# A change to a kernel

A Trainium2 kernel in Tile for eight cores. Each change is traced through the code before it is run; then its result is given, and at the end why.

## The inputs

From the reference program:

~~~python
kernel_name = 'mk_adaln_d1_jaxref_r8_6d157e'
~~~

The reference program's inputs, by name, type and shape, before any split over the cores:

~~~text
L0_attn_x: bfloat16 [2, 1024, 128]
L0_attn_Wk: bfloat16 [128, 128]
L0_attn_Wq: bfloat16 [128, 128]
L0_attn_Wv: bfloat16 [128, 128]
L0_attn_Wo: bfloat16 [128, 128]
L0_attn_bo: bfloat16 [128]
L0_attn_kln_w: bfloat16 [8]
L0_attn_kln_b: bfloat16 [8]
L0_attn_qln_w: bfloat16 [8]
L0_attn_qln_b: bfloat16 [8]
L0_ffn_router_w: bfloat16 [128, 8]
L0_ffn_w1: bfloat16 [8, 128, 512]
L0_ffn_b1: bfloat16 [8, 512]
L0_ffn_w2: bfloat16 [8, 512, 128]
L0_ffn_b2: bfloat16 [8, 128]
L0_c: bfloat16 [2, 128]
L0_wmod: bfloat16 [128, 768]
~~~

## The kernel

This version passes the check below.

~~~python
import numpy as np
import ml_dtypes
import concourse.bass as bass
import concourse.tile as tile
from concourse import mybir
from concourse.kernels.custom_comms.mesh import tile_mesh_allgather_device
F32 = mybir.dt.float32
BF = mybir.dt.bfloat16
U32 = mybir.dt.uint32
ACT = mybir.ActivationFunctionType
OP = mybir.AluOpType
AX = mybir.AxisListType
ENG = mybir.EngineType
GROUPS = [list(range(8))]
P = 128
EPS = 1e-5
ACT_EXPERTS = ((7,), (0, 2, 4))
def input_shard_spec():
    return {
        "L0_attn_x": ("core_a", None, None),
        "L0_c": ("core_a", None),
    }
def _const_table():
    p = np.arange(P)
    ident = np.eye(P)
    cen = ident - (p[:, None] // 8 == p[None, :] // 8) / 8.0
    blk8 = (p[:, None] // 8 == p[None, :] // 8) / 8.0
    strict = (p[:, None] < p[None, :]) * 1.0
    hm = (p[:, None] // 8 == np.arange(16)[None, :]) * 1.0
    io = np.broadcast_to(np.arange(8.0)[None, :], (P, 8))
    sel = np.array([[0.0 if q % 8 in s else 1.0 for s in ACT_EXPERTS] for q in p])
    return np.concatenate([ident, cen, blk8, strict, hm, io, sel], 1).astype(ml_dtypes.bfloat16)
def _core_table():
    out = np.zeros((8, P, 56))
    k = np.arange(P)
    m = np.arange(32)
    for pid in range(8):
        b, j = pid // 4, pid % 4
        out[pid, :, :32] = np.where(k[:, None] <= 4 * m[None, :] + j, 3.0e38, 0.0)
        for r in range(8):
            rb, rj = r // 4, r % 4
            out[pid, :, 32 + r] = rb == b
            out[pid, :, 40 + r] = rb == b and rj <= j
            out[pid, :, 48 + r] = rb < b
    return out.astype(ml_dtypes.bfloat16)
def kernel(tc: tile.TileContext, ins: dict, outs: list) -> None:
    nc = tc.nc
    x = ins["L0_attn_x"]
    out = outs[0]
    pid = nc.partition_id()
    j = pid % 4
    ctab = nc.inline_tensor(_const_table(), name="ctab")
    ptab = nc.inline_tensor(_core_table(), name="ptab")
    with (
        tc.tile_pool(name="cst", bufs=1) as cst,
        tc.tile_pool(name="wk", bufs=2) as wk,
        tc.tile_pool(name="pp", bufs=4) as pp,
        tc.tile_pool(name="sc", bufs=2, space=bass.MemoryType.PSUM) as scp,
        tc.tile_pool(name="nd", bufs=1, space=bass.MemoryType.PSUM) as ndp,
        tc.tile_pool(name="yp", bufs=1, space=bass.MemoryType.PSUM) as ypp,
        tc.tile_pool(name="mm", bufs=2, space=bass.MemoryType.PSUM) as mmp,
    ):
        xa = cst.tile([P, 8, P], BF, name="xa")
        x3 = x[0].rearrange("(k p) d -> p k d", p=P)
        cT = cst.tile([P, 1], BF, name="cT")
        ct = cst.tile([P, 4 * P + 26], BF, name="ct")
        wmod = cst.tile([P, 6 * P], BF, name="wmod")
        wkq = cst.tile([P, 2, P], BF, name="wkq")
        wv = cst.tile([P, P], BF, name="wv")
        nc.sync.dma_start(xa[:, 0:2, :], x3[:, 0:2, :])
        nc.scalar.dma_start(xa[:, 2:4, :], x3[:, 2:4, :])
        nc.scalar.dma_start(cT[:], ins["L0_c"][:, :].rearrange("a d -> d a"))
        nc.sync.dma_start(ct[:], ctab[:, :])
        nc.sync.dma_start(wmod[:, 0 : 2 * P], ins["L0_wmod"][:, 0 : 2 * P])
        nc.sync.dma_start(wkq[:, 0, :], ins["L0_attn_Wk"][:, :])
        nc.sync.dma_start(wkq[:, 1, :], ins["L0_attn_Wq"][:, :])
        nc.sync.dma_start(xa[:, 4:8, :], x3[:, 4:8, :])
        nc.sync.dma_start(wv[:], ins["L0_attn_Wv"][:, :])
        nc.sync.dma_start(wmod[:, 2 * P : 6 * P], ins["L0_wmod"][:, 2 * P : 6 * P])
        ident = ct[:, 0:P]
        cen = ct[:, P : 2 * P]
        blk8 = ct[:, 2 * P : 3 * P]
        strict = ct[:, 3 * P : 4 * P]
        hmask = ct[:, 4 * P : 4 * P + 16]
        eidx = ct[:, 4 * P + 16 : 4 * P + 24]
        esel = ct[0:8, 4 * P + 24 : 4 * P + 26]
        lnw = cst.tile([P, 4], BF, name="lnw")
        for i, n in enumerate(["L0_attn_kln_w", "L0_attn_qln_w", "L0_attn_qln_b"]):
            src = ins[n][:]
            nc.gpsimd.dma_start(
                lnw[:, i : i + 1],
                bass.AP(tensor=src.tensor, offset=src.offset, ap=[[0, 16], [1, 8], [1, 1]]),
            )
        pt = cst.tile([P, 56], BF, name="pt")
        nc.sync.dma_start(pt[:], ptab[bass.ds(pid, 1), :, :].rearrange("a p f -> (a p) f"))
        cmask = pt[:, 0:32]
        wo = cst.tile([P, P], BF, name="wo")
        nc.sync.dma_start(wo[:], ins["L0_attn_Wo"][:, :])
        bo = cst.tile([P, P], BF, name="bo")
        nc.sync.dma_start(bo[:], ins["L0_attn_bo"][:].partition_broadcast(P))
        xq = cst.tile([P, 2, P], BF, name="xq")
        nc.sync.dma_start(
            xq[:].unsqueeze(2),
            x[0].rearrange("(q p j) d -> p q j d", q=2, j=4)[:, :, bass.ds(j, 1), :],
        )
        rw = cst.tile([P, 8], BF, name="rw")
        nc.sync.dma_start(rw[:], ins["L0_ffn_router_w"][:, :])
        b1n = cst.tile([8, 512], BF, name="b1n")
        nc.sync.dma_start(b1n[:], ins["L0_ffn_b1"][:, :])
        b2t = cst.tile([8, P], BF, name="b2t")
        nc.sync.dma_start(b2t[:], ins["L0_ffn_b2"][:, :])
        w1 = cst.tile([P, 8, 512], BF, name="w1")
        w2 = cst.tile([P, 8, 4, P], BF, name="w2")
        for e in range(0, 8, 2):
            nc.sync.dma_start(w1[:, e : e + 2, :], ins["L0_ffn_w1"][e : e + 2].rearrange("e d f -> d e f"))
            nc.sync.dma_start(
                w2[:, e : e + 2], ins["L0_ffn_w2"][e : e + 2].rearrange("e (p t) d -> p e t d", t=4)
            )
        w1v = w1[:].rearrange("p e (f t) -> p e t f", t=4)
        order = tc.manual_schedule(engines={ENG.PE, ENG.Activation, ENG.DVE, ENG.Pool})
        order.__enter__()
        nc.scalar.preload_act_table_set("natural_log_exp_and_others")
        wz = cst.tile([P, 512], BF, name="wz")
        nc.vector.memset(wz[:], 0.0)
        def warm(k, n=512):
            wp = ypp.tile([P, 512], F32, tag="yp", name="wp")
            for _ in range(k):
                nc.tensor.matmul(wp[:, 0:n], wz[:, 0:P], wz[:, 0:n], start=True, stop=True)
        epsc = cst.tile([P, 1], F32, name="epsc")
        nc.vector.memset(epsc[:], EPS)
        c01 = cst.tile([P, 2, 2], F32, name="c01")
        nc.vector.memset(c01[:, :, 0:1], 0.0)
        nc.vector.memset(c01[:, :, 1:2], 1.0)
        vx = cst.tile([P, 8, 16, 9], BF, name="vx")
        nc.vector.memset(vx[:, :, :, 8:9], 1.0)
        pbd = cst.tile([P, 3, 2, 8, P], BF, name="pbd")
        for i in range(3):
            nc.vector.memset(pbd[:, i, :, :, 0 : 32 * (i + 1)], 0.0)
        ones = cst.tile([P, P], BF, name="ones")
        nc.gpsimd.memset(ones[:], 1.0)
        hmx = cst.tile([P, 16, P], BF, name="hmx")
        for hh in range(2):
            nc.gpsimd.tensor_copy(
                hmx[:, 8 * hh : 8 * hh + 8], hmask[:, 8 * hh : 8 * hh + 8].unsqueeze(2).to_broadcast([P, 8, P])
            )
        qsc = cst.tile([P, 2], F32, name="qsc")
        kws = wk.tile([P, 1], F32, name="kws")
        nc.gpsimd.tensor_scalar(kws[:], lnw[:, 0:1], 8.0 ** -0.5, None, OP.mult)
        nc.gpsimd.tensor_tensor(qsc[:], lnw[:, 1:3], kws[:].to_broadcast([P, 2]), OP.mult)
        es = cst.tile([8, 2], F32, name="es")
        idf = cst.tile([P, P], F32, name="idf")
        nc.gpsimd.tensor_copy(es[:], esel)
        nc.gpsimd.tensor_copy(idf[:], ident)
        st = wk.tile([P, 8, 6], F32, name="st")
        mv = wk.tile([P, 8, 2], F32, name="mv")
        rs = wk.tile([P, 8], F32, name="rs")
        xn = cst.tile([P, 8, P], BF, name="xn")
        hT = cst.tile([P, 8, P], BF, name="hT")
        def ln_stats(hf):
            for kt in range(4 * hf, 4 * hf + 4):
                nc.vector.bn_stats(st[:, kt, :], xa[:, kt, :])
            for kt in range(4 * hf, 4 * hf + 4):
                nc.vector.bn_aggr(mv[:, kt, :], st[:, kt, :])
        def ln_rs(hf):
            ks = slice(4 * hf, 4 * hf + 4)
            nc.scalar.activation(rs[:, ks], mv[:, ks, 1], ACT.Ln, bias=epsc[:])
            nc.scalar.activation(rs[:, ks], rs[:, ks], ACT.Exp, scale=-0.5)
        def ln_xn(eng, kt):
            eng.tensor_scalar(
                xn[:, kt, :], xa[:, kt, :], mv[:, kt, 0:1], rs[:, kt : kt + 1], OP.subtract, OP.mult
            )
        def ln_tp(kt, tp):
            nc.tensor.transpose(tp[:, kt % 4, :], xn[:, kt, :], ident)
        def ln_h(k0, k1, tp):
            nc.vector.tensor_scalar(
                hT[:, k0:k1, :], tp[:, k0 % 4 : k0 % 4 + k1 - k0, :], mc[:, 1:2], mc[:, 0:1], OP.mult, OP.add
            )
        se = wk.tile([P, 1], F32, name="se")
        sil = cst.tile([P, 1], BF, name="sil")
        mc = cst.tile([P, 4], F32, name="mc")
        def modulation(g):
            modc = mmp.tile([P, 2], F32, tag="mm", name="modc")
            for n in range(2):
                i = 3 * g + n
                nc.tensor.matmul(modc[:, n : n + 1], wmod[:, i * P : (i + 1) * P], sil[:], start=True, stop=True)
            nc.vector.tensor_tensor(mc[:, 2 * g : 2 * g + 2], modc[:], c01[:, 0, :], OP.add)
        gg = cst.tile([P, 2, P], F32, name="gg")
        wog = cst.tile([P, P], BF, name="wog")
        xqg = cst.tile([P, 2, P], F32, name="xqg")
        silb = cst.tile([P, P], BF, name="silb")
        grow = {}
        def gates_mm(g):
            grow[g] = mmp.tile([P, P], F32, tag="mm", name="modr")
            nc.tensor.matmul(grow[g][:], silb[:], wmod[:, (2 + 3 * g) * P : (3 + 3 * g) * P], start=True, stop=True)
        def gates(g):
            mr = wk.tile([P, P], F32, name="mr")
            nc.vector.tensor_copy(mr[:], grow[g][:])
            sg = wk.tile([P, P], F32, name="sg")
            ab = wk.tile([P, P], F32, name="ab")
            nc.gpsimd.tensor_scalar(sg[:], mr[:], 0.0, 2.0, OP.is_ge, OP.mult)
            nc.gpsimd.tensor_scalar(sg[:], sg[:], -1.0, None, OP.add)
            nc.gpsimd.tensor_tensor(ab[:], sg[:], mr[:], OP.mult)
            nc.gpsimd.tensor_scalar(ab[:], ab[:], 0.25, None, OP.max)
            nc.gpsimd.tensor_tensor(gg[:, g, :], sg[:], ab[:], OP.mult)
            if g == 0:
                nc.gpsimd.tensor_tensor(wog[:], wo[:], gg[:, 0, :], OP.mult)
                bog = wk.tile([P, P], F32, name="bog")
                nc.gpsimd.tensor_tensor(bog[:], bo[:], gg[:, 0, :], OP.mult)
                for qt in range(2):
                    nc.gpsimd.tensor_tensor(xqg[:, qt, :], xq[:, qt, :], bog[:], OP.add)
        wT = cst.tile([P, 2, P], BF, name="wT")
        wc = cst.tile([P, 2, P], BF, name="wc")
        kT = cst.tile([P, 8, P], BF, name="kT")
        qp = cst.tile([P, 2, P], BF, name="qp")
        qm = cst.tile([P, 2, 16, P], BF, name="qm")
        hTj = hT[:].rearrange("p k (m j) -> p k m j", j=4)
        class KProj:
            def __init__(self, k0, k1, pool, tag):
                self.k0, self.k1, self.n = k0, k1, (k1 - k0) * P
                self.pool, self.tag = pool, tag
            def mm(self):
                self.ps = self.pool.tile([P, 2, self.n], F32, tag=self.tag, name="kps")
                nc.tensor.matmul(
                    self.ps[:, 0, :],
                    wc[:, 0, :],
                    hT[:, self.k0 : self.k1, :].rearrange("p a b -> p (a b)"),
                    start=True,
                    stop=True,
                )
            def sq(self):
                self.sqt = wk.tile([P, self.n], BF, tag="sq", name="sq")
                nc.scalar.activation(self.sqt[:], self.ps[:, 0, :], ACT.Square)
            def var(self):
                nc.tensor.matmul(self.ps[:, 1, :], blk8, self.sqt[:], start=True, stop=True)
            def ln(self):
                self.rk = wk.tile([P, self.n], F32, tag="rk", name="rk")
                nc.scalar.activation(self.rk[:], self.ps[:, 1, :], ACT.Ln, bias=epsc[:])
            def exp(self):
                nc.scalar.activation(self.rk[:], self.rk[:], ACT.Exp, scale=-0.5)
            def mul(self):
                nc.vector.tensor_tensor(
                    kT[:, self.k0 : self.k1, :].rearrange("p a b -> p (a b)"), self.ps[:, 0, :], self.rk[:], OP.mult
                )
        class QProj(KProj):
            def __init__(self, qt):
                KProj.__init__(self, 0, 1, mmp, "mm")
                self.qt = qt
            def mm(self):
                self.ps = mmp.tile([P, 2, P], F32, tag="mm", name="qps")
                nc.tensor.matmul(
                    self.ps[:, 0, :].rearrange("p (a b c) -> p a b c", b=32, c=1),
                    wc[:, 1, :],
                    hTj[:, 4 * self.qt : 4 * self.qt + 4, :, bass.ds(j, 1)],
                    start=True,
                    stop=True,
                )
            def mul(self):
                self.qh = wk.tile([P, P], F32, name="qh")
                nc.vector.tensor_tensor(self.qh[:], self.ps[:, 0, :], self.rk[:], OP.mult)
            def aff(self):
                nc.vector.tensor_scalar(qp[:, self.qt, :], self.qh[:], qsc[:, 0:1], qsc[:, 1:2], OP.mult, OP.add)
        def mask_q(qt, h0, h1, eng=nc.vector):
            eng.tensor_tensor(
                qm[:, qt, h0:h1, :],
                qp[:, qt, :].unsqueeze(1).to_broadcast([P, h1 - h0, P]),
                hmx[:, h0:h1, :],
                OP.mult,
            )
        class VProj:
            def __init__(self, hf):
                self.hf = hf
            def mm(self):
                pool, tag = (scp, "sc") if self.hf == 0 else (ypp, "yp")
                self.ps = pool.tile([P, 4, P], F32, tag=tag, name="vps")
                for kt in range(4):
                    nc.tensor.matmul(self.ps[:, kt, :], hT[:, 4 * self.hf + kt, :], wv[:], start=True, stop=True)
            def ev(self, act):
                k = 4 * self.hf
                o = vx[:, k : k + 4, :, 0:8].rearrange("p k h i -> p (k h) i")
                i = self.ps[:].rearrange("p k (h i) -> p (k h) i", i=8)
                if act:
                    nc.scalar.activation(o, i, ACT.Copy)
                else:
                    nc.vector.tensor_copy(o, i)
        nd = ndp.tile([P, 2, 16, 9], F32, name="nd")
        units = [(qt, hh, kt) for qt in range(2) for hh in range(2) for kt in range(4 * qt + 4)]
        spt = {}
        ppt = {}
        def scores(u, c):
            qt, hh, kt = units[u]
            m0 = max(0, 32 * (kt - 4 * qt))
            if u == 0:
                spt[u, c] = (
                    mmp.tile([P, 4, P], F32, tag="mm", name="s0")
                    if c == 0
                    else ypp.tile([P, 4, P], F32, tag="yp", name="s0")
                )[:]
            elif c == 0:
                s = scp.tile([P, 8, P], F32, tag="sc", name="s")
                spt[u, 0], spt[u, 1] = s[:, 0:4], s[:, 4:8]
                spt[u] = s
            nc.tensor.matmul(
                spt[u, c][:, :, m0:P],
                kT[:, kt, :],
                qm[:, qt, 8 * hh + 4 * c : 8 * hh + 4 * c + 4, m0:P],
                start=True,
                stop=True,
            )
        def expo(u):
            qt, hh, kt = units[u]
            i = kt - 4 * qt
            m0 = max(0, 32 * i)
            if i <= 0:
                pb = pp.tile([P, 8, P], BF, tag="pb", name="pb")[:]
            else:
                pb = pbd[:, i - 1, hh]
            if u == 0:
                for c in range(2):
                    nc.scalar.activation(pb[:, 4 * c : 4 * c + 4, :], spt[u, c], ACT.Exp)
            else:
                nc.scalar.activation(pb[:, :, m0:P], spt.pop(u)[:, :, m0:P], ACT.Exp)
            ppt[u] = pb
        def causal(u):
            qt, hh, kt = units[u]
            i = kt - 4 * qt
            if i >= 0:
                pb = ppt[u]
                eng = nc.vector
                eng.tensor_tensor(
                    pb[:, :, 32 * i : 32 * i + 32],
                    pb[:, :, 32 * i : 32 * i + 32],
                    cmask.unsqueeze(1).to_broadcast([P, 8, 32]),
                    OP.min,
                )
        def av(u):
            qt, hh, kt = units[u]
            pb = ppt.pop(u)
            for h in range(8):
                nc.tensor.matmul(
                    nd[:, qt, 8 * hh + h, :],
                    pb[:, h, :],
                    vx[:, kt, 8 * hh + h, :],
                    start=(hh, kt, h) == (0, 0, 0),
                    stop=(hh, kt, h) == (1, 4 * qt + 3, 7),
                    skip_group_check=True,
                )
        x1 = cst.tile([P, 2, P], F32, name="x1")
        h2T = cst.tile([P, 2, P], BF, name="h2T")
        em = cst.tile([P, 2, 8], BF, name="em")
        em32 = cst.tile([P, 2, 8], F32, name="em32")
        gk = cst.tile([P, 2], F32, name="gk")
        acc = cst.tile([P, 2, P], F32, name="acc")
        class Post:
            def __init__(self, qt):
                self.qt = qt
            def norm(self):
                rd = wk.tile([P, 16], F32, name="rd")
                nc.vector.reciprocal(rd[:], nd[:, self.qt, :, 8])
                self.o = wk.tile([P, 16, 8], BF, name="o")
                nc.vector.tensor_tensor(
                    self.o[:], nd[:, self.qt, :, 0:8], rd[:].unsqueeze(2).to_broadcast([P, 16, 8]), OP.mult
                )
            def tr(self):
                otp = mmp.tile([P, P], BF, tag="mm", name="otp")
                nc.tensor.transpose(otp[:], self.o[:].rearrange("p h i -> p (h i)"), ident)
                self.oT = wk.tile([P, P], BF, name="oT")
                nc.vector.tensor_copy(self.oT[:], otp[:])
            def wo(self):
                op = mmp.tile([P, P], F32, tag="mm", name="op")
                nc.tensor.matmul(op[:], self.oT[:], wog[:], start=True, stop=True)
                xr = x1[:, self.qt, :]
                nc.vector.tensor_tensor(xr, op[:], xqg[:, self.qt, :], OP.add)
                s2 = wk.tile([P, 6], F32, name="s2")
                self.m2 = wk.tile([P, 2], F32, name="m2")
                nc.vector.bn_stats(s2[:], xr)
                nc.vector.bn_aggr(self.m2[:], s2[:])
            def ln(self):
                self.r2 = wk.tile([P, 1], F32, name="r2")
                nc.scalar.activation(self.r2[:], self.m2[:, 1:2], ACT.Ln, bias=epsc[:])
                nc.scalar.activation(self.r2[:], self.r2[:], ACT.Exp, scale=-0.5)
            def hn(self):
                self.h = wk.tile([P, P], BF, name="hn")
                nc.vector.tensor_scalar(
                    self.h[:], x1[:, self.qt, :], self.m2[:, 0:1], self.r2[:], OP.subtract, OP.mult
                )
            def tr2(self):
                tp = mmp.tile([P, P], BF, tag="mm", name="tp2")
                nc.tensor.transpose(tp[:], self.h[:], ident)
                nc.vector.tensor_scalar(h2T[:, self.qt, :], tp[:], mc[:, 3:4], mc[:, 2:3], OP.mult, OP.add)
        class Route:
            def __init__(self, qt):
                self.qt = qt
            def mm(self):
                self.lg = mmp.tile([P, 8], F32, tag="mm", name="lg")
                nc.tensor.matmul(self.lg[:], h2T[:, self.qt, :], rw[:], start=True, stop=True)
            def pick(self):
                qt = self.qt
                self.ls = wk.tile([P, 8], F32, name="ls")
                nc.vector.tensor_copy(self.ls[:], self.lg[:])
                mx = wk.tile([P, 8], F32, name="mx")
                nc.vector.max(mx[:], self.ls[:])
                ix = wk.tile([P, 8], U32, name="ix")
                nc.vector.max_index(ix[:], mx[:], self.ls[:])
                self.nmx = wk.tile([P, 1], F32, name="nmx")
                nc.vector.tensor_scalar(self.nmx[:], mx[:, 0:1], -1.0, None, OP.mult)
                ixf = wk.tile([P, 1], F32, name="ixf")
                nc.vector.tensor_copy(ixf[:], ix[:, 0:1])
                nc.vector.tensor_scalar(em[:, qt, :], eidx, ixf[:], None, OP.is_equal)
                nc.gpsimd.tensor_copy(em32[:, qt, :], em[:, qt, :])
            def gate(self):
                ex = wk.tile([P, 8], F32, name="ex")
                sm = wk.tile([P, 1], F32, name="sm")
                nc.scalar.activation(ex[:], self.ls[:], ACT.Exp, bias=self.nmx[:], accum_out=sm[:])
                nc.vector.reciprocal(gk[:, self.qt : self.qt + 1], sm[:])
            def bias(self):
                etp = mmp.tile([8, P], BF, tag="mm", name="etp")
                nc.tensor.transpose(etp[:], em[:, self.qt, :], ident)
                self.eT = wk.tile([8, P], BF, name="eT")
                nc.vector.tensor_copy(self.eT[:], etp[:])
            def bias2(self):
                yb = mmp.tile([P, P], F32, tag="mm", name="yb")
                nc.tensor.matmul(yb[:], self.eT[:], cb[:, self.qt, :], start=True, stop=True)
                nc.scalar.activation(acc[:, self.qt, :], yb[:], ACT.Copy)
        rk_in = cst.tile([P, 8, P], BF, name="rk_in")
        rk_row = cst.tile([P, 8, P], BF, name="rk_row")
        rk_all = cst.tile([P, 8, P], BF, name="rk_all")
        def rank_weights():
            def bc(k):
                return pt[:, 32 + 8 * k : 40 + 8 * k].unsqueeze(2).to_broadcast([P, 8, P])
            on, ii = (t.unsqueeze(1).to_broadcast([P, 8, P]) for t in (strict, ident))
            nc.gpsimd.tensor_tensor(rk_in[:], on, bc(0), OP.mult)
            nc.gpsimd.tensor_tensor(rk_all[:], ii, bc(1), OP.mult)
            nc.gpsimd.tensor_tensor(rk_in[:], rk_in[:], rk_all[:], OP.add)
            nc.gpsimd.tensor_copy(rk_row[:], bc(0))
            nc.gpsimd.tensor_copy(rk_all[:], bc(2))
        b1t = cst.tile([P, 8, 4], BF, name="b1t")
        b1f = cst.tile([P, 8, 4], F32, name="b1f")
        nb1 = cst.tile([P, 8, 4], F32, name="nb1")
        cb = cst.tile([8, 2, P], BF, name="cb")
        bsb = cst.tile([P, 8], F32, name="bsb")
        def bias_in():
            btp0 = mmp.tile([P, 4, 8], BF, tag="mm", name="btp0")
            for t in range(4):
                nc.tensor.transpose(btp0[:, t, :], b1n[:].rearrange("e (f t) -> e t f", t=4)[:, t, :], ident[0:8, 0:8])
            nc.vector.tensor_copy(b1t[:].rearrange("p e t -> p t e"), btp0[:])
            nc.gpsimd.tensor_scalar(nb1[:], b1t[:], -1.0, None, OP.mult)
            nc.gpsimd.tensor_copy(b1f[:], b1t[:])
        def bias_mid():
            bps = mmp.tile([P, 8], F32, tag="mm", name="bps")
            for e in range(8):
                for f in range(4):
                    nc.tensor.matmul(bps[:, e : e + 1], w2[:, e, f, :], b1t[:, e, f : f + 1], start=f == 0, stop=f == 3)
            nc.vector.tensor_copy(bsb[:], bps[:])
        def bias_out():
            btp = mmp.tile([8, P], F32, tag="mm", name="btp")
            nc.tensor.transpose(btp[:], bsb[:], idf[:])
            for qt in range(2):
                nc.vector.scalar_tensor_tensor(cb[:, qt, :], btp[:], es[:, qt : qt + 1], b2t[:], OP.mult, OP.add)
        hps = {}
        def moe_up(qt, e):
            act = e in ACT_EXPERTS[qt]
            pool, tag = (mmp, "mm") if qt == 0 else (scp, "sc")
            hp = pool.tile([P, 4, P], F32, tag=tag, name="hp")
            h1 = wk.tile([P, 4, P], BF, name="h1", bufs=4)
            for f in range(4):
                nc.tensor.matmul(hp[:, f, :], w1v[:, e, f, :], h2T[:, qt, :], start=True, stop=True)
            if act:
                for f in range(4):
                    nc.scalar.activation(h1[:, f, :], hp[:, f, :], ACT.Relu, bias=b1f[:, e, f : f + 1])
            else:
                nc.vector.tensor_tensor(
                    h1[:], hp[:], nb1[:, e, :].unsqueeze(2).to_broadcast([P, 4, P]), OP.max
                )
            hps[qt, e] = h1
        def moe_down(qt, e):
            h1 = hps.pop((qt, e))
            pool, tag = (mmp, "mm") if qt == 1 and e % 2 else (ypp, "yp")
            yp = pool.tile([P, P], F32, tag=tag, name="yp")
            for f in range(4):
                nc.tensor.matmul(yp[:], h1[:, f, :], w2[:, e, f, :], start=f == 0, stop=f == 3)
            nc.vector.scalar_tensor_tensor(
                acc[:, qt, :], yp[:], em32[:, qt, e : e + 1], acc[:, qt, :], OP.mult, OP.add
            )
        q0, q1 = QProj(0), QProj(1)
        ka, kb = KProj(0, 2, mmp, "mm"), KProj(2, 4, scp, "sc")
        kc, kd = KProj(4, 6, mmp, "mm"), KProj(6, 8, mmp, "mm")
        v0, v1 = VProj(0), VProj(1)
        warm(8)
        nc.scalar.activation(se[:], cT[:], ACT.Exp, scale=-1.0)
        ln_stats(0)
        ln_rs(0)
        nc.vector.tensor_scalar(se[:], se[:], 1.0, None, OP.add)
        nc.vector.reciprocal(se[:], se[:])
        nc.vector.tensor_tensor(sil[:], se[:], cT[:], OP.mult)
        ln_xn(nc.vector, 0)
        modulation(0)
        wtp = scp.tile([P, 2, P], BF, tag="sc", name="wtp")
        for a in range(2):
            nc.tensor.transpose(wtp[:, a, :], wkq[:, a, :], ident)
        nc.scalar.activation(wT[:], wtp[:], ACT.Copy)
        tpa = mmp.tile([P, 4, P], BF, tag="mm", name="tpa")
        tpb = mmp.tile([P, 4, P], BF, tag="mm", name="tpb")
        warm(1)
        ln_tp(0, tpa)
        ln_xn(nc.vector, 1)
        ln_tp(1, tpa)
        ln_xn(nc.vector, 2)
        wcp = scp.tile([P, 2, P], F32, tag="sc", name="wcp")
        for a in range(2):
            nc.tensor.matmul(wcp[:, a, :], wT[:, a, :], cen, start=True, stop=True)
        nc.scalar.activation(wc[:], wcp[:], ACT.Copy)
        ln_tp(2, tpb)
        ln_h(0, 2, tpa)
        ln_xn(nc.vector, 3)
        warm(1)
        ln_tp(3, tpb)
        ln_h(2, 4, tpb)
        nc.vector.tensor_copy(silb[:], sil[:].to_broadcast([P, P]))
        warm(1)
        ka.mm()
        q0.mm()
        kb.mm()
        v0.mm()
        ka.sq()
        q0.sq()
        ka.var()
        q0.var()
        warm(5)
        ln_stats(1)
        v0.ev(False)
        ka.ln()
        q0.ln()
        ka.exp()
        q0.exp()
        nc.scalar.activation(rs[:, 4:8], mv[:, 4:8, 1], ACT.Ln, bias=epsc[:])
        kb.sq()
        nc.scalar.activation(rs[:, 4:8], rs[:, 4:8], ACT.Exp, scale=-0.5)
        kb.var()
        warm(2)
        ka.mul()
        q0.mul()
        ln_xn(nc.vector, 4)
        q0.aff()
        ln_xn(nc.vector, 5)
        mask_q(0, 0, 4)
        mask_q(0, 4, 8)
        mask_q(0, 8, 16, nc.gpsimd)
        kb.ln()
        kb.exp()
        scores(0, 0)
        scores(0, 1)
        kb.mul()
        ln_xn(nc.vector, 6)
        ln_xn(nc.vector, 7)
        scores(1, 0)
        scores(1, 1)
        tp1 = mmp.tile([P, 4, P], BF, tag="mm", name="tp1")
        for kt in range(4, 8):
            ln_tp(kt, tp1)
        ln_h(4, 8, tp1)
        p0, p1, r0, r1 = Post(0), Post(1), Route(0), Route(1)
        todo = {
            0: [],
            1: [q1.mm],
            2: [q1.sq, q1.var],
            3: [q1.ln, q1.exp, q1.mul, q1.aff, lambda: gates_mm(0)],
            4: [lambda: mask_q(1, 0, 8), lambda: gates(0), v1.mm],
            5: [lambda: v1.ev(False)],
            6: [kc.mm, lambda: mask_q(1, 8, 16, nc.gpsimd)],
            7: [kc.sq, kc.var, lambda: modulation(1)],
            8: [kc.ln, kd.mm, p0.norm],
            9: [kc.exp, kc.mul, kd.sq, kd.var, p0.tr],
            10: [kd.ln, kd.exp, p0.wo, bias_in],
            11: [kd.mul, p0.ln, p0.hn],
            12: [p0.tr2, bias_mid],
            13: [r0.mm, r0.pick, bias_out],
            14: [r0.gate, r0.bias, lambda: gates_mm(1)],
            15: [r0.bias2, lambda: gates(1), rank_weights],
        }
        up_at = {15: 0, 16: 1, 17: 2, 18: 3, 19: 4, 20: 5, 22: 6}
        dn_at = {16: [0], 17: [1], 18: [2], 19: [3], 21: [4], 22: [5]}
        n = len(units)
        for u in range(n):
            if u >= 1 and u + 1 < n:
                scores(u + 1, 0)
                scores(u + 1, 1)
            expo(u)
            causal(u)
            if u >= 1:
                av(u - 1)
            for f in todo.get(u, []):
                f()
            for e in dn_at.get(u, []):
                moe_down(0, e)
            if u in up_at:
                moe_up(0, up_at[u])
        av(n - 1)
        p1.norm()
        moe_up(0, 7)
        p1.tr()
        moe_down(0, 6)
        warm(1)
        p1.wo()
        moe_down(0, 7)
        p1.ln()
        p1.hn()
        warm(5)
        p1.tr2()
        warm(2)
        r1.mm()
        moe_up(1, 0)
        r1.pick()
        eall = cst.tile([P, 8, 16], BF, name="eall")
        tile_mesh_allgather_device(
            tc, eall[:], em[:].rearrange("p q e -> p (q e)"), "R p f -> S p R f", replica_groups=GROUPS
        )
        moe_up(1, 1)
        r1.gate()
        r1.bias()
        r1.bias2()
        yq = cst.tile([P, 2, P], BF, name="yq")
        yall = cst.tile([P, 2, 8, P], BF, name="yall")
        ov = out.rearrange("b (q p j) d -> q p b (j d)", q=2, j=4)
        pps = {}
        g2 = wk.tile([P, 2], F32, name="g2")
        def rank_mm(q):
            pps[q] = mmp.tile([P, 8], F32, tag="mm", name="pps")
            todo = [(rk_in[:, r, :], eall[:, r, 8 * q : 8 * q + 8]) for r in range(8)]
            todo += [(rk_all[:, r, :], eall[:, r, 8 * i : 8 * i + 8]) for r in range(8) for i in range(2)]
            if q:
                todo += [(rk_row[:, r, :], eall[:, r, 0:8]) for r in range(8)]
            for i, (w, v) in enumerate(todo):
                nc.tensor.matmul(pps[q][:], w, v, start=i == 0, stop=i == len(todo) - 1)
        def keep(q):
            pj = wk.tile([P, 8], F32, name="pj")
            pos = wk.tile([P, 1], F32, name="pos")
            nc.vector.scalar_tensor_tensor(
                pj[:], pps[q][:], 1.0, em32[:, q, :], OP.mult, OP.mult, accum_out=pos[:]
            )
            nc.vector.tensor_scalar(
                g2[:, q : q + 1], pos[:], 256.5, gk[:, q : q + 1], OP.is_le, OP.mult
            )
        def finish(q):
            yt = wk.tile([P, P], F32, name="yt")
            nc.vector.scalar_tensor_tensor(yt[:], acc[:, q, :], g2[:, q : q + 1], gg[:, 1, :], OP.mult, OP.mult)
            nc.vector.tensor_tensor(yq[:, q, :], yt[:], x1[:, q, :], OP.add)
            tile_mesh_allgather_device(tc, yall[:, q], yq[:, q, :], "R p f -> S p R f", replica_groups=GROUPS)
            nc.sync.dma_start(ov[q], yall[:, q].rearrange("p (b j) d -> p b (j d)", b=2))
        for e in range(2, 10):
            if e < 8:
                moe_up(1, e)
            moe_down(1, e - 2)
            if e == 5:
                rank_mm(0)
                rank_mm(1)
                keep(0)
            if e == 6:
                finish(0)
                keep(1)
        finish(1)
        order.__exit__(None, None, None)
~~~

## The check

Each version is built for the chip and then run in the instruction-level simulator with its race detector on. The run must end, and the outputs must be finite and agree with the reference within bounds. A version can fail by a data race, a semaphore race, a deadlock, NaN or inf, wrong values, a read of memory that it has not written, or a refusal by the build. The simulator fills memory that was never written with NaN and refuses most reads of bytes that still belong to an earlier tile. Tile gives a tile its slot at its first write; tiles of one tag take their slots in the order in which the code first writes them, while other ready work may be reordered; a deadlock over slots is found when the kernel is built. The race detector takes semaphore waits and drains, with what follows from them, as order. Queue order serves between TensorE's matmuls and transposes, except in the row-tile case below; on another engine it does not order a compute instruction's write after an earlier compute instruction's read, whatever the distance. It also counts as data races, when nothing orders them, two engines on one PSUM bank and 32-partition quadrant, reads included; two matmuls from different row tiles of one tiling mode into one bank and quadrant; and two Pool instructions in which different Q7 cores both read or both write the same 16 partitions, the cores being counted from each operand's start partition. A wait on an engine's compute instruction covers its earlier compute instructions. Most reads of SBUF or PSUM bytes last written under another tensor's name are refused, padding included.

## Change 1, to the kernel above

~~~diff
--- before.py
+++ after.py
@@ -445,12 +445,14 @@
             nc.vector.tensor_copy(b1t[:].rearrange("p e t -> p t e"), btp0[:])
             nc.gpsimd.tensor_scalar(nb1[:], b1t[:], -1.0, None, OP.mult)
             nc.gpsimd.tensor_copy(b1f[:], b1t[:])
-        def bias_mid():
-            bps = mmp.tile([P, 8], F32, tag="mm", name="bps")
-            for e in range(8):
+        def bias_mid(k):
+            bps = mmp.tile([P, 2], F32, tag="mm", name="bps")
+            for e in (2 * k, 2 * k + 1):
                 for f in range(4):
-                    nc.tensor.matmul(bps[:, e : e + 1], w2[:, e, f, :], b1t[:, e, f : f + 1], start=f == 0, stop=f == 3)
-            nc.vector.tensor_copy(bsb[:], bps[:])
+                    nc.tensor.matmul(
+                        bps[:, e % 2 : e % 2 + 1], w2[:, e, f, :], b1t[:, e, f : f + 1], start=f == 0, stop=f == 3
+                    )
+            nc.vector.tensor_copy(bsb[:, 2 * k : 2 * k + 2], bps[:])
         def bias_out():
             btp = mmp.tile([8, P], F32, tag="mm", name="btp")
             nc.tensor.transpose(btp[:], bsb[:], idf[:])
@@ -560,20 +562,20 @@
         ln_h(4, 8, tp1)
         p0, p1, r0, r1 = Post(0), Post(1), Route(0), Route(1)
         todo = {
-            0: [],
-            1: [q1.mm],
+            0: [lambda: warm(1)],
+            1: [q1.mm, lambda: warm(1)],
             2: [q1.sq, q1.var],
-            3: [q1.ln, q1.exp, q1.mul, q1.aff, lambda: gates_mm(0)],
-            4: [lambda: mask_q(1, 0, 8), lambda: gates(0), v1.mm],
-            5: [lambda: v1.ev(False)],
-            6: [kc.mm, lambda: mask_q(1, 8, 16, nc.gpsimd)],
-            7: [kc.sq, kc.var, lambda: modulation(1)],
-            8: [kc.ln, kd.mm, p0.norm],
-            9: [kc.exp, kc.mul, kd.sq, kd.var, p0.tr],
-            10: [kd.ln, kd.exp, p0.wo, bias_in],
-            11: [kd.mul, p0.ln, p0.hn],
-            12: [p0.tr2, bias_mid],
-            13: [r0.mm, r0.pick, bias_out],
+            3: [q1.ln, q1.exp, q1.mul, q1.aff, lambda: gates_mm(0), lambda: warm(1)],
+            4: [lambda: mask_q(1, 0, 8), lambda: gates(0), v1.mm, lambda: modulation(1)],
+            5: [lambda: v1.ev(False), kc.mm],
+            6: [kc.sq, lambda: mask_q(1, 8, 16, nc.gpsimd), kd.mm],
+            7: [kc.var, lambda: warm(1)],
+            8: [kc.ln, kc.exp, kc.mul, kd.sq, p0.norm, bias_in, lambda: warm(1)],
+            9: [kd.var, p0.tr, lambda: bias_mid(0)],
+            10: [kd.ln, kd.exp, kd.mul, p0.wo, lambda: bias_mid(1)],
+            11: [p0.ln, p0.hn, lambda: bias_mid(2)],
+            12: [p0.tr2, lambda: bias_mid(3)],
+            13: [r0.mm, r0.pick, bias_out, lambda: warm(1)],
             14: [r0.gate, r0.bias, lambda: gates_mm(1)],
             15: [r0.bias2, lambda: gates(1), rank_weights],
         }
~~~

### Trace

1. Hunk by hunk.
 - `bias_mid` becomes `bias_mid(k)`. Its "mm" tile shrinks from [P, 8] to [P, 2], it handles experts 2k and 2k+1, and it copies into `bsb[:, 2k:2k+2]`.
 - `todo` 0, 1, 3, 7, 8 and 13 gain `warm(1)`, each a "yp" tile.
 - `modulation(1)` moves from 7 to 4, `kc.mm` from 6 to 5, and `kd.mm` from 8 to 6.
 - `kc.sq` moves from 7 to 6. `kc.var` stays at 7. `kc.exp` and `kc.mul` move from 9 to 8.
 - `kd.sq` moves from 9 to 8, `kd.mul` from 11 to 10, and `bias_in` from 10 to 8.
 - `bias_mid` is spread over 9 to 12.
 - PSUM tags touched: "mm" (2 slots, one bank each) and "yp" (1 slot).

2. `bias_mid` arithmetic. For k=0, e is 0 and 1, with columns e%2 = 0 and 1, copied to `bsb[:, 0:2]`. For k=1, e is 2 and 3, again columns 0 and 1, copied to `bsb[:, 2:4]`. For k=3, e is 6 and 7, copied to `bsb[:, 6:8]`. All eight columns are written by unit 12, and `bias_out` at unit 13 transposes the whole of `bsb`. The lambdas hold literal arguments, so no late binding occurs.

3. Could the second expert's `start` spoil the first column? The Trainium skill's PSUM page says `first_mm` clears bits over the bank, not data, and that only open groups are hurt. Column 0 has had its f = 0..3 before column 1 starts, so its sum is complete and no later matmul touches it. The copy reads only the two written columns.

4. Operands of the early bias work. `b1n` and `w2` are loaded by sync DMAs issued before the schedule opens, and these wait on no engine work. `b1t` is written by the vector copy in `bias_in` at unit 8, and `bias_mid(0)` is at unit 9. `b1f` and `nb1` are produced on Pool at unit 8, long before `moe_up(0, 0)` at unit 15. The Pool operations cover all 128 partitions from partition 0, so each core keeps to its own rows.

5. The "yp" slot at units 0 and 1. The preceding tile is `s0` for c=1, read by `expo(0)` on ACT. The warm matmul at unit 0 comes after `expo(0)` in the code and must wait for that read. Does `expo(0)` need any later PE work? It needs only `scores(0, 0)` and `scores(0, 1)`, which are earlier. The warm tiles at 1 and 3 have no reader, so they follow earlier PE writes.

6. The "yp" slot later. `v1.mm` at unit 4 follows the warm tile of unit 3. `v1.ev(False)` reads it on DVE at unit 5. The warm at 7 waits on that read, which depends only on `v1.mm`. The warms at 8 and 13 have a free slot. The next user is `moe_down(0, 0)` at unit 16. Each warm writes a fresh tile from `wz`, memset at the start, so no live data is overwritten.

7. "mm" slots, first part. Before the loop come `s0` (slot A) and `tp1` (slot B).
 - Unit 1: `q1.mm` takes A after `expo(0)`.
 - Unit 3: `gates_mm(0)` takes B, since `ln_h(4, 8, tp1)` is done by then. `q1.mul` at unit 3 frees A.
 - Unit 4: the copy in `gates(0)` frees B. `modc` takes a free slot, and its vector add frees it within the same unit.
 - Unit 5: `kc.mm` takes one slot.
 - Unit 6: `kd.mm` takes the other.
 Every release in this stretch sits earlier in the code than the tile that needs it.

8. "mm" slots with both held by `kc` and `kd`. No new "mm" tile appears at unit 7. At unit 8, `kc.ln, kc.exp, kc.mul` precede `bias_in`, so `btp0` takes kc's slot after `kc.mul`. On DVE, `kc.mul` stands before the `btp0` copy, so there is no cycle.

9. Unit 9: `kd.var, p0.tr, bias_mid(0)` while kd's slot is held until `kd.mul` at unit 10. Does `otp` need kd's slot? If slots rotated strictly, `otp` would wait on `kd.mul`, which stands behind the `oT` copy on DVE: a cycle.
 The earlier order tests this. There `kc` and `modc` held the two slots, and `kd`, `otp` and `op` followed. Strict rotation would give `kd` kc's slot, `otp` modc's and `op` kd's, with `kd.mul` at 11 behind the `op` reader at 10. That is the same cycle, yet that version builds. So a tile takes whichever slot is free, matching "allocate slots from free pool". Here `btp0`'s slot is free after its copy at unit 8, `otp` takes it, its copy frees it, and `bps` takes it next.

10. Units 10 to 13. `kd.mul` precedes `p0.wo`, so two slots are available.
 - `op` is read by the add into `x1`, then `bps` for k=1 follows.
 - Unit 11 has `bps` for k=2.
 - Unit 12 has `tp2`, then `bps` for k=3.
 - Unit 13 has `lg` and `btp`.
 Each has its DVE reader within its own step, and the order from unit 14 on is unchanged.

11. Data timing of the projections. kT blocks 4 and 5 are needed by unit 12, whose scores are issued at iteration 11; `kc.mul` is at 8. Blocks 6 and 7 are needed by unit 14, issued at 13; `kd.mul` is at 10. `hT[:, 4:8]` is written before the loop, ahead of `kc.mm` at 5 and `kd.mm` at 6. `mc[:, 2:4]` is written at unit 4 and read by `p0.tr2` at 12, while the earlier `ln_h` reads concern columns 0 and 1.

12. Shared "sq" and "rk" tags, two slots each. `kc.sq` at 6 and `kd.sq` at 8 reuse slots of `kb` and `q1`, whose `var` matmuls are past. `kc.ln` and `kd.ln` reuse `rk` slots read by `kb.mul` and `q1.mul`, both earlier. Within `kps`, `var` depends on `sq`'s output and `ln` on `var`, and Tile orders engines sharing a bank of one tile, so no bank collision arises.

13. `p0.norm` at 8 follows `av(7)`, the last unit of qt 0, as before. `modulation(1)` needs `sil` and wmod columns 3P to 5P, both loaded or computed without loop work. The extra DVE copies add no dependence from an earlier queue entry to a later one.

14. Weighing. No fault was found. The riskiest place is `otp` at unit 9 while `kd` still holds an "mm" slot. It is closed by `kc.mul` and then the `btp0` copy at unit 8, which free the other slot ahead of it, under the free-pool rule that the earlier order also requires. The forecast is a pass, with a slot deadlock as the residual risk.

Verdict before the run: it passes the check (chance of passing: 88 in 100).

### Result

The version passed the check.

## Why change 1 passed

A near version deadlocked:

~~~text
concourse.bass_interp.DeadlockException: Deadlock detected!
Tile modc_499 (needed by I-500, InstMatmult from kernel.py::185) is waiting for a slot of tag 'mm' of pool 'mm' (bufs=2); all of that tag's slots are held by kps_465, kps_483.
If the tiles on a line above must be live at the same time, raise bufs= for their tag or give some of them another tag.
Core 0, ins I-501, InstMatmult from kernel.py::185 deadlocked waiting for instruction I-500, InstMatmult from kernel.py::185 to start in instruction I-501
Core 0, ins I-502, InstTensorTensor from kernel.py::186 deadlocked waiting for instruction I-501, InstMatmult from kernel.py::185 to complete in instruction I-502
[cut]
~~~

From that version to this one:

~~~diff
--- before.py
+++ after.py
@@ -567,8 +567,8 @@
             2: [q1.sq, q1.var],
             3: [q1.ln, q1.exp, q1.mul, q1.aff, lambda: gates_mm(0), lambda: warm(1)],
-            4: [lambda: mask_q(1, 0, 8), lambda: gates(0), v1.mm],
+            4: [lambda: mask_q(1, 0, 8), lambda: gates(0), v1.mm, lambda: modulation(1)],
             5: [lambda: v1.ev(False), kc.mm],
             6: [kc.sq, lambda: mask_q(1, 8, 16, nc.gpsimd), kd.mm],
-            7: [kc.var, lambda: modulation(1), lambda: warm(1)],
+            7: [kc.var, lambda: warm(1)],
             8: [kc.ln, kc.exp, kc.mul, kd.sq, p0.norm, bias_in, lambda: warm(1)],
             9: [kd.var, p0.tr, lambda: bias_mid(0)],
~~~

The tightest place is the two-slot "mm" tag while `kc` and `kd` each hold a tile. `kc.mm` at unit 5 and `kd.mm` at unit 6 take both slots, and the first release is `kc.mul` at unit 8. Unit 7 is now `7: [kc.var, lambda: warm(1)]`, which asks for no "mm" tile.

`modulation(1)` stands in unit 4, after `q1.mul` and after the `mr` copy of `gates(0)` have emptied the tag. Its own `mc` add then frees `modc` before `kc.mm`.

The near version kept `modulation(1)` at unit 7. Its message says `modc_499` waits for a slot while "all of that tag's slots are held by kps_465, kps_483". Only `ka`, `kc` and `kd` name an "mm" tile `kps`, and `ka.mul` stands before the loop, so these are the tiles of `kc` and `kd`. From the code, the `mc` add (I-502) waits on those matmuls, and `kc.mul`, the releasing read, is written behind that add on the manually ordered DVE queue, so the cycle closes.

The rule comes from the code and the message: with bufs=2, a third tile of one tag must not be first written while the reads that would free the other two both stand behind its own reader on the same manually ordered engine. In the kernel before the change `kd.mm` came at unit 8, after `modulation(1)`, so only `kc` was held there.

On a chip. No chip run of this version is shown, and a pass in the simulator leaves that open.

The trace in hindsight. Steps 7 and 8 decided it: `modc` is placed at unit 4 where its "vector add frees it within the same unit", and "No new "mm" tile appears at unit 7". The message confirms that `kc` and `kd` fill the tag.

Recounted: of blocks 4 and 5 the first is needed at unit 12, and of blocks 6 and 7 at unit 14; wmod columns 3P to 5P; `bsb` is filled in four pairs.

Step 9 rested on an inference that a tile takes any free slot; the pass supports it, since strict rotation would give `otp` the slot of `kd` and close a cycle. Step 14 called `otp` the riskiest place, while the near run closed its cycle at `modulation(1)`.

To carry over. When stages are moved in a manually ordered Tile schedule, list the live tiles of each PSUM tag unit by unit, and check that any new tile finds a slot that is free or whose last use does not wait, directly or through other work, for that tile's own writer or reader, be it by data or by standing behind them on the same engine.
